# Division of the closing layer-norm tiles between ScalarE and VectorE, with its semaphores and output DMAs

A Trainium2 kernel in raw Bass, reviewed for correctness before it was run.

## The reference

~~~python
import numpy as np
import jax
import jax.numpy as jnp
def _softmax(x, axis=-1):
    return jax.nn.softmax(x, axis=axis)
def _gelu(x):
    return jax.nn.gelu(x, approximate=True)
def _silu(x):
    return jax.nn.silu(x)
def _sigmoid(x):
    return jax.nn.sigmoid(x)
def _layernorm(x, axis=-1, eps=1e-05):
    m = jnp.mean(x, axis=axis, keepdims=True)
    v = jnp.var(x, axis=axis, keepdims=True)
    return (x - m) / jnp.sqrt(v + eps)
def _scatter_add(tgt, idx, src, axis=0):
    return tgt.at[idx].add(src)
def _segment_sum(src, seg, n):
    return jax.ops.segment_sum(src, seg, n)
kernel_name = 'mk_decoder_postln_d1_seqx_r4_52bafe'
def setup_inputs(seed: int=0):
    np.random.seed(seed)
    _w = jnp.asarray
    def _rec_inputs():
        import jax
        import jax.numpy as jnp
        _rk = jax.random.key(seed)
        x = -0.0002928 + 1 * jax.random.normal(jax.random.fold_in(_rk, 1), (2, 1024, 256), jnp.float32)
        _lenS = 1024 - jax.random.randint(jax.random.fold_in(_rk, 7), (2,), 0, max(1, 1024 // 4) + 1, jnp.int32)
        _lenS2 = 64 - jax.random.randint(jax.random.fold_in(_rk, 8), (2,), 0, max(1, 64 // 4) + 1, jnp.int32)
        _ctx_1024P = jax.random.normal(jax.random.fold_in(_rk, 11), (2, 16, 256), jnp.float32)
        _ctx_1024c = jax.random.dirichlet(jax.random.fold_in(_rk, 511), 0.3 * jnp.ones((16,), jnp.float32), (2, 64))
        _ctx_1024t = jnp.einsum('bsk,bkd->bsd', _ctx_1024c, _ctx_1024P)
        _ctx_1024t = _ctx_1024t * jax.lax.rsqrt(jnp.mean(jnp.square(_ctx_1024t)) + 1e-12) * 0.953939
        ctx_1024 = 4.13588e-05 + 0.999923 * (_ctx_1024t + 0.3 * jax.random.normal(jax.random.fold_in(_rk, 611), (2, 64, 256), jnp.float32))
        return (x, ctx_1024)
    x, ctx_1024 = _rec_inputs()
    def _L0_attn_setup():
        import jax, jax.numpy as jnp
        import numpy as np
        B, T, D_MODEL, D_STATE = (8, 512, 256, 64)
        key = jax.random.key(seed)
        ks = jax.random.split(key, 10)
        def lecun(k, shape):
            fan_in = shape[0]
            return jax.random.normal(k, shape, dtype=jnp.float32) / jnp.sqrt(jnp.float32(fan_in))
        return {'x': jax.random.normal(ks[0], (B, T, D_MODEL), dtype=jnp.float32), 'W_in': lecun(ks[1], (D_MODEL, D_STATE)), 'b_in': jnp.zeros((D_STATE,), dtype=jnp.float32), 'W_gate': lecun(ks[2], (D_MODEL, D_MODEL)), 'b_gate': jnp.zeros((D_MODEL,), dtype=jnp.float32), 'W_out': lecun(ks[3], (D_MODEL, D_MODEL)), 'b_out': jnp.zeros((D_MODEL,), dtype=jnp.float32), 'A': lecun(ks[4], (D_STATE, D_STATE)) * 0.1, 'Bm': lecun(ks[5], (D_STATE, D_STATE)), 'C': lecun(ks[6], (D_MODEL, D_STATE)), 'D': lecun(ks[7], (D_MODEL, D_STATE))}
    _L0_attn_all = _L0_attn_setup()
    _L0_attn_in = {k: v for k, v in _L0_attn_all.items() if k in ('W_in', 'b_in', 'W_gate', 'b_gate', 'W_out', 'b_out', 'A', 'Bm', 'C', 'D')}
    del _L0_attn_all
    def _L0_xattn_setup():
        import jax, jax.numpy as jnp
        import numpy as np
        import math
        EMBED_DIM = 256
        NUM_HEADS = 16
        D_K = EMBED_DIM // NUM_HEADS
        B, S_DEC, S_ENC = (4, 256, 512)
        key = jax.random.key(seed)
        ks = jax.random.split(key, 12)
        s = 1.0 / math.sqrt(EMBED_DIM)
        return {'Q_decoder': jax.random.normal(ks[0], (B, S_DEC, EMBED_DIM), jnp.float32), 'K_encoder': jax.random.normal(ks[1], (B, S_ENC, EMBED_DIM), jnp.float32), 'V_encoder': jax.random.normal(ks[2], (B, S_ENC, EMBED_DIM), jnp.float32), 'Wq': jax.random.normal(ks[3], (EMBED_DIM, EMBED_DIM), jnp.float32) * s, 'bq': jnp.zeros((EMBED_DIM,), jnp.float32), 'Wk': jax.random.normal(ks[4], (EMBED_DIM, EMBED_DIM), jnp.float32) * s, 'bk': jnp.zeros((EMBED_DIM,), jnp.float32), 'Wv': jax.random.normal(ks[5], (EMBED_DIM, EMBED_DIM), jnp.float32) * s, 'bv': jnp.zeros((EMBED_DIM,), jnp.float32), 'Wo': jax.random.normal(ks[6], (EMBED_DIM, EMBED_DIM), jnp.float32) * s, 'bo': jnp.zeros((EMBED_DIM,), jnp.float32)}
    _L0_xattn_all = _L0_xattn_setup()
    _L0_xattn_in = {k: v for k, v in _L0_xattn_all.items() if k in ('Wq', 'bq', 'Wk', 'bk', 'Wv', 'bv', 'Wo', 'bo')}
    del _L0_xattn_all
    def _L0_ffn_setup():
        import jax, jax.numpy as jnp
        import numpy as np
        B, S, H = (4, 512, 256)
        E = 8
        GS = 2
        NG = E // GS
        F = int(H * 4 * (2.0 / 3.0))
        key = jax.random.key(seed)
        ks = jax.random.split(key, 7)
        sc_h = 1.0 / np.sqrt(H)
        sc_f = 1.0 / np.sqrt(F)
        return {'x': jax.random.normal(ks[0], (B, S, H), dtype=jnp.float32), 'Wr': jax.random.normal(ks[1], (H, E), dtype=jnp.float32) * sc_h, 'br': jnp.zeros((E,), dtype=jnp.float32), 'W_up': jax.random.normal(ks[2], (NG, H, F), dtype=jnp.float32) * sc_h, 'b_up': jax.random.normal(ks[3], (NG, F), dtype=jnp.float32) * 0.01, 'W_down': jax.random.normal(ks[4], (E, F, H), dtype=jnp.float32) * sc_f, 'b_down': jax.random.normal(ks[5], (E, H), dtype=jnp.float32) * 0.01}
    _L0_ffn_all = _L0_ffn_setup()
    _L0_ffn_in = {k: v for k, v in _L0_ffn_all.items() if k in ('Wr', 'br', 'W_up', 'b_up', 'W_down', 'b_down')}
    del _L0_ffn_all
    return {'x': x, 'ctx_1024': ctx_1024, 'L0_attn_W_in': _L0_attn_in['W_in'], 'L0_attn_b_in': _L0_attn_in['b_in'], 'L0_attn_W_gate': _L0_attn_in['W_gate'], 'L0_attn_b_gate': _L0_attn_in['b_gate'], 'L0_attn_W_out': _L0_attn_in['W_out'], 'L0_attn_b_out': _L0_attn_in['b_out'], 'L0_attn_A': _L0_attn_in['A'], 'L0_attn_Bm': _L0_attn_in['Bm'], 'L0_attn_C': _L0_attn_in['C'], 'L0_attn_D': _L0_attn_in['D'], 'L0_xattn_Wq': _L0_xattn_in['Wq'], 'L0_xattn_bq': _L0_xattn_in['bq'], 'L0_xattn_Wk': _L0_xattn_in['Wk'], 'L0_xattn_bk': _L0_xattn_in['bk'], 'L0_xattn_Wv': _L0_xattn_in['Wv'], 'L0_xattn_bv': _L0_xattn_in['bv'], 'L0_xattn_Wo': _L0_xattn_in['Wo'], 'L0_xattn_bo': _L0_xattn_in['bo'], 'L0_ffn_Wr': _L0_ffn_in['Wr'], 'L0_ffn_br': _L0_ffn_in['br'], 'L0_ffn_W_up': _L0_ffn_in['W_up'], 'L0_ffn_b_up': _L0_ffn_in['b_up'], 'L0_ffn_W_down': _L0_ffn_in['W_down'], 'L0_ffn_b_down': _L0_ffn_in['b_down']}
def reference(x, ctx_1024, L0_attn_W_in, L0_attn_b_in, L0_attn_W_gate, L0_attn_b_gate, L0_attn_W_out, L0_attn_b_out, L0_attn_A, L0_attn_Bm, L0_attn_C, L0_attn_D, L0_xattn_Wq, L0_xattn_bq, L0_xattn_Wk, L0_xattn_bk, L0_xattn_Wv, L0_xattn_bv, L0_xattn_Wo, L0_xattn_bo, L0_ffn_Wr, L0_ffn_br, L0_ffn_W_up, L0_ffn_b_up, L0_ffn_W_down, L0_ffn_b_down):
    import jax
    import jax.numpy as jnp
    def _L0_attn_ref(x, W_in, b_in, W_gate, b_gate, W_out, b_out, A, Bm, C, D):
        import jax, jax.numpy as jnp
        import numpy as np
        B, T, D_MODEL, D_STATE = (8, 512, 256, 64)
        u = x @ W_in + b_in
        gate = jax.nn.sigmoid(x @ W_gate + b_gate)
        u_t_first = jnp.swapaxes(u, 0, 1)
        h0 = jnp.zeros((x.shape[0], A.shape[0]), dtype=x.dtype)
        def step(h, u_t):
            h = h @ A + u_t @ Bm
            return (h, h)
        _, hs = jax.lax.scan(step, h0, u_t_first)
        hs = jnp.swapaxes(hs, 0, 1)
        y = jnp.einsum('btn,dn->btd', hs, C) + jnp.einsum('btn,dn->btd', u, D)
        y = y * gate
        return y @ W_out + b_out
    def _L0_xattn_ref(Q_decoder, K_encoder, V_encoder, Wq, bq, Wk, bk, Wv, bv, Wo, bo):
        import jax, jax.numpy as jnp
        import numpy as np
        import math
        EMBED_DIM = 256
        NUM_HEADS = 16
        D_K = EMBED_DIM // NUM_HEADS
        B, S_DEC, S_ENC = (4, 256, 512)
        b, sd, d = Q_decoder.shape
        se = K_encoder.shape[1]
        Q = (Q_decoder @ Wq + bq).reshape(b, sd, NUM_HEADS, D_K).transpose(0, 2, 1, 3)
        K = (K_encoder @ Wk + bk).reshape(b, se, NUM_HEADS, D_K).transpose(0, 2, 1, 3)
        V = (V_encoder @ Wv + bv).reshape(b, se, NUM_HEADS, D_K).transpose(0, 2, 1, 3)
        scores = jnp.einsum('bhqd,bhkd->bhqk', Q, K) / math.sqrt(D_K)
        attn = jax.nn.softmax(scores, axis=-1)
        out = jnp.einsum('bhqk,bhkd->bhqd', attn, V)
        out = out.transpose(0, 2, 1, 3).reshape(b, sd, d)
        return out @ Wo + bo
    def _L0_ffn_ref(x, Wr, br, W_up, b_up, W_down, b_down):
        import jax, jax.numpy as jnp
        import numpy as np
        B, S, H = (4, 512, 256)
        E = 8
        GS = 2
        NG = E // GS
        F = int(H * 4 * (2.0 / 3.0))
        b, s, h = x.shape
        n_tok = b * s
        k = n_tok // E
        xf = x.reshape(n_tok, h)
        logits = xf @ Wr + br
        Sm = jax.nn.softmax(logits, axis=-1)
        G_t, idx_t = jax.lax.top_k(Sm.T, k)
        G = G_t.T
        idx = idx_t.T
        tokens = xf[idx]
        group = jnp.arange(E) // GS
        Wu = W_up[group]
        bu = b_up[group]
        mid = jax.nn.silu(jnp.einsum('keh,ehf->kef', tokens, Wu) + bu)
        out = jnp.einsum('kef,efh->keh', mid, W_down) + b_down
        y = jnp.zeros_like(xf).at[idx].add(G[..., None] * out)
        return y.reshape(b, s, h)
    x = _layernorm(x + _L0_attn_ref(x, L0_attn_W_in, L0_attn_b_in, L0_attn_W_gate, L0_attn_b_gate, L0_attn_W_out, L0_attn_b_out, L0_attn_A, L0_attn_Bm, L0_attn_C, L0_attn_D), axis=-1)
    x = _layernorm(x + _L0_xattn_ref(x, ctx_1024, ctx_1024, L0_xattn_Wq, L0_xattn_bq, L0_xattn_Wk, L0_xattn_bk, L0_xattn_Wv, L0_xattn_bv, L0_xattn_Wo, L0_xattn_bo), axis=-1)
    x = _layernorm(x + _L0_ffn_ref(x, L0_ffn_Wr, L0_ffn_br, L0_ffn_W_up, L0_ffn_b_up, L0_ffn_W_down, L0_ffn_b_down), axis=-1)
    return x
_drawn_inputs = setup_inputs
def setup_inputs(seed=0):
    import zlib
    import numpy as np
    out = dict(_drawn_inputs(seed))
    spreads = {'L0_attn_b_in': (0.0, 0.1),
     'L0_attn_b_gate': (0.0, 0.378),
     'L0_attn_b_out': (0.0, 0.1),
     'L0_xattn_bq': (0.0, 0.1),
     'L0_xattn_bk': (0.0, 2.0),
     'L0_xattn_bv': (0.0, 0.1),
     'L0_xattn_bo': (0.0, 0.1),
     'L0_ffn_br': (0.0, 0.1)}
    factors = {'L0_ffn_b_up': 25.417, 'L0_ffn_b_down': 8.0}
    for name, (base, spread) in spreads.items():
        noise = np.random.default_rng([zlib.crc32(name.encode()), seed]).standard_normal(out[name].shape)
        drawn = base * np.exp(spread * noise) if base else spread * noise
        out[name] = jnp.asarray(drawn.astype(out[name].dtype))
    for name, factor in factors.items():
        out[name] = (out[name] * factor).astype(out[name].dtype)
    return out
~~~

## The kernel before

This version passed the check below.

Parts that the change does not touch are left out, as marked.

~~~python
from contextlib import ExitStack
import concourse.bass as bass
from concourse import mybir
def decoder_block(
    nc, x, ctx, w_in, b_in, w_gate, b_gate, w_out, b_out, a_mat, b_mat, c_mat, d_mat,
    wq, bq, wk, bk, wv, bv, wo, bo, wr, br, w_up, b_up, w_down, b_down, out,
):
    F32, F32R, BF16 = mybir.dt.float32, mybir.dt.float32r, mybir.dt.bfloat16
    F16 = mybir.dt.float16
    I32, U32 = mybir.dt.int32, mybir.dt.uint32
    I16 = mybir.dt.int16
    ALU, ACT, AX = mybir.AluOpType, mybir.ActivationFunctionType, mybir.AxisListType
    B, T, D = x.shape
    P = 128
    KC = D // P
    TOK = B * T
    L = 8
    CH = T // L
    NT = TOK // P
    NB = 4
    BLK = TOK // NB
    TPB = BLK // P
    NS = w_in.shape[1]
    SE = ctx.shape[1]
    DK = 16
    HD = D // DK
    PR = HD // 2
    E = wr.shape[1]
    TOP = TOK // E
    NG = w_up.shape[0]
    GS = E // NG
    F = w_up.shape[2]
    FC = -(-F // P)
    FP = FC * P
    FR = F - (FC - 1) * P
    assert 3 * FR + 2 == P
    RW = D + E
    EPS = 1e-5
    SCALE = DK ** -0.5
    ROUNDS = 15
    HIGH_ROUNDS = 7
    STEP = [2.0 ** (28 - 2 * r) for r in range(ROUNDS)]
    UNIT = [2.0 ** 16 if r < HIGH_ROUNDS else 1.0 for r in range(ROUNDS)]
    KQ = 3 * 32
    FAR = 4096
    PAIR = 2
    PAIRS = E // PAIR
    PR_ROWS = 16 * PAIR
    LAG = {"z1": -5, "mx": 2, "nmt": 6, "sc": 7}
    LOW_BY_DVE = 2
    EARLY_ROWS = 3
    LAST_THIRD = (8, 10, 12)
    SECOND_LATER = 2
    SECOND_BY_ACT = 9
    CENTRE_UNIT = -4
    TURN_UNIT = 5
    THROUGH_UNIT = 6
    LOGITS_LATER, TURN_LATER = 2, 3
    BIASED_AT = {18: 0, 23: 1}
    HALF = TPB // 2 * P
    HALVES = 2 * NB
    SUMS_AT = {TPB * n + 11: n for n in range(NB)}
    VALUES_AT, SPREAD_AT, Z2_AT = {}, {}, {}
    for k in range(HALVES):
        VALUES_AT.setdefault(TPB * (k // 2) + 11 + (k % 2 if k < HALVES - 1 else 0), []).append(k)
        SPREAD_AT.setdefault(TPB * (k // 2) + 12, []).append(k)
    for t in range(NT):
        Z2_AT.setdefault(25 + (t - (NT - TPB)) // 2 if t >= NT - TPB else 22 if t == 10 else t + 13, []).append(t)
    RAW_UNIT = NT + LAG["sc"]
    UNITS = range(LAG["z1"], max(Z2_AT) + 1)
    LEVELS = [1 << k for k in range(7)]
    SOFTMAX_AT = (slice(0, NT - TPB), slice(NT - TPB, NT))
    es = ExitStack()
    with es:
        def dram(name, shape):
            return nc.dram_tensor(name, shape, F32, kind="Internal").ap()
        routed = dram("routed_rows", (TOK, RW))
        summed = dram("summed_rows", (TOK, D))
        top = [16512]
        def place(name, shape, dt, at=None):
            size = 2 if dt in (BF16, F16, I16) else 4
            for s in shape[1:]:
                size *= s
            size = -(-size // 32) * 32
            if at is None:
                at = top[0]
# ... lines 87 to 142 left out
        LGT = place("LGT", [P, P], F32)
# ... lines 144 to 151 left out
        X = place("X", [P, NT, RW], F32)
# ... lines 153 to 155 left out
        XH = place("XH", [P, NB, KC, BLK], F32R)
        XL = place("XL", [P, NB, KC, BLK], F32R)
        QH = place("QH", [P, 2, KC, BLK], F32R, offset_of["XH"])
        QL = place("QL", [P, 2, KC, BLK], F32R, offset_of["XL"])
        HU = place("HU", [P, TOK], F32)
        NMT = place("NMT", [P, 2, BLK], F32R, offset_of["HU"])
# ... lines 162 to 164 left out
        G = place("G", [P, NB, KC, BLK], F32)
        QS = place("QS", [P, 2, PR, BLK], F32R)
        PT0 = place("PT0", [P, PR, BLK], F32)
        PT = [PT0, PT1]
        WIN = [place(n, [P, KC, P], F32R) for n in ("WINH", "WINL")]
        WG = [place(n, [P, KC, D], F32R) for n in ("WGH", "WGL")]
        WOUT = place("WOUT", [P, KC, D], F32)
        WQ = place("WQ", [P, KC, D], F32)
        WO = place("WO", [P, KC, RW], F32)
        W1 = place("W1", [P, D], F32)
        KS = place("KS", [P, PR, B, P], F32R)
        KM = place("KM", [P, B, KC, HD // KC, SE], F32R)
        VB = place("VB", [P, B, PR, 2, DK], F32)
        SUMW = place("SUMW", [P, PR * 34], F32)
        ATT = place("ATT", [P, 4, KC, HALF], F32)
        PW = place("PW", [NS, L + 1, NS], F32, offset_of["ATT"])
        PB = place("PB", [NS, 6, NS], F32, end_of["PW"])
        TW = place("TW", [NS, 9, NS], F32)
        HS = place("HS", [NS, B, CH + 1], F32)
        NMF = place("NMF", [P, TPB, HD], F32)
        NMS = place("NMS", [P, 2, TPB, PR, 2, 2], F32R)
        REC = place("REC", [P, 2, P], F32, offset_of["W1"])
        assert end_of["REC"] <= end_of["W1"]
        SEL = place("SEL", [32, PR, P], F32R)
        SPREAD = place("SPREAD", [P, TPB, KC, P], F32, offset_of["SEL"])
        assert end_of["SPREAD"] <= end_of["SEL"]
        VAL = place("VAL", [P, 2, KC, HALF], F32, end_of["NMT"])
# ... lines 192 to 218 left out
        kf_s = staged("kf_s", [P, KC, B, 2, SE])
        kh_s = staged("kh_s", [P, KC, B, 2, SE], F32R)
        kl_s = staged("kl_s", [P, KC, B, 2, SE], F32R)
        sel_s = staged("sel_s", [32, PR, 2, SE])
        top[0] = PHASE3
        idx = place("idx", [P, NT], I32)
        WUR = place("WUR", [P, 2, KC, FP], F32)
        WDR = place("WDR", [P, 2, FC, D], F32)
        XG = place("XG", [P, NT, RW], F32)
        assert end_of["WDR"] <= offset_of["X1_2"]
        FTH = place("FTH", [P, 4, KC, TOP], F32R, offset_of["X"])
        FTL = place("FTL", [P, 4, KC, TOP], F32R, end_of["FTH"])
        ML = place("ML", [P, 4, FC, TOP], F32R)
        MH = place("MH", [P, 4, FC, TOP], F32R)
        OHH = place("OHH", [P, PAIRS, NT, 16, PAIR], F16, offset_of["MH"] + 2 * FC * TOP * 4)
        OHL = place("OHL", [P, PAIRS, NT, 16, PAIR], F16, end_of["OHH"])
        OHT = place("OHT", [P, PAIRS, NT, 16, PAIR], F16, end_of["OHL"])
        token_b = place("token_b", [P, NT, PR_ROWS], F16, offset_of["MH"] + FC * TOP * 4)
        assert end_of["OHT"] <= end_of["MH"]
        WUH = place("WUH", [P, 2, KC, FP], F32R)
        WUL = place("WUL", [P, 2, KC, FP], F32R)
        WDH = place("WDH", [P, 3, FC, D], F32R)
        WDL = place("WDL", [P, 3, FC, D], F32R)
        OUT = place("OUT", [P, 4, D], F32)
        Y = place("Y", [P, NT, D], F32)
        ROWS = [place("ROWS0", [P, TOK], F32R, offset_of["WUR"]), place("ROWS1", [P, TOK], F32R)]
        row_id = place("row_id", [P, TOK], I32, offset_of["Y"])
        own_row = place("own_row", [P, 2], F32)
        OUTH = place("OUTH", [P, 2, D], F32R, end_of["ROWS0"])
        OUTL = place("OUTL", [P, 2, D], F32R, end_of["OUTH"])
        BY_PE = 4
        assert end_of["OUTL"] <= end_of["WUR"]
        LAST_GROUPS = ((0, 4), (4, 4), (8, 4), (12, 2), (14, 2))
        LAST_BY_ACT = 3
        top[0] = offset_of["ML"]
        bits = place("bits", [P, 2, P], I32)
        HV = place("HV", [P, P], F32)
        LV = place("LV", [P, P], F32)
        left = place("left", [P, 2, P], F32)
        junk = place("junk", [P, 2, P], BF16)
        junk_a = place("junk_a", [P, P], BF16)
        junk_n = place("junk_n", [P, 3], BF16)
        back = place("back", [P, ROUNDS], F32)
        high_end = place("high_end", [P, 1], F32)
        low_part = place("low_part", [P, 1], F32)
        cnt = place("cnt", [P, ROUNDS, 3], BF16)
        low_end = place("low_end", [P, 1], I32)
        thr_i = place("thr_i", [P, 1], I32)
        rt = place("rt", [P, E], F32)
        gt = place("gt", [P, E, NT], BF16)
        ge = place("ge", [P, E, NT], BF16)
        eq = place("eq", [P, E, NT], BF16)
        cig = place("cig", [P, E, NT], BF16)
        cie = place("cie", [P, E * B, NT // B], BF16)
        slot_g = place("slot_g", [P, E, NT], F32)
        slot = place("slot", [P, NT, E], I16)
        digits = place("digits", [P, 2, NT, E], I16)
        lh = place("lh", [PR_ROWS, PAIRS, PAIR, 8, 16], F16)
        assert top[0] <= end_of["ML"]
        bank = [es.enter_context(nc.psum_tensor(f"bank{k}", [P, 512], F32)) for k in range(8)]
        step_table = bank[7][:, 256:256 + 8 * ROUNDS].rearrange("p (r j) -> p r j", j=8)
        high_part = bank[7][:, 384:385].bitcast(I32)
        low_bits = bank[7][:, 0:P]
        ident_e = bank[7][:, 392:392 + E]
        def sem(name):
            return es.enter_context(nc.semaphore(name))
        filled = [sem(f"filled{k}") for k in range(8)]
        moved = [sem(f"moved{k}") for k in range(8)]
        def live(g, stage):
# ... lines 288 to 303 left out
        POWERS = [1 << k for k in range(9)]
# ... lines 305 to 318 left out
        CARRY_GATES = {0: [(0, 0)], 1: [(0, 1)], 3: [(1, 0)], 4: [(1, 1)], 5: [(2, 0)], 6: [(2, 1)]}
        TABLES_AT = {11: (0, 1), 12: (3,), 18: (2,), 23: (8, 9)}
        TABLES_FIRST = {19: (4, 5), 20: (6, 7)}
        GATE_UNITS = {-1: (4, 5), 2: (6,), 3: (7,)}
        GATE_BANKS = (2, 3, 5, 4, 2, 3, 4, 5)
        Y_BANKS = ((2, 3), (2, 3), (4, 5), (4, 5))
        Q_BANK = 1
        POWER_AT = {j: POWERS[4 + j] for j in range(L // 2)}
        POWER_LAST = 0
# ... lines 328 to 331 left out
        KT_AT = {0: 0, 1: 1}
        V_LEVEL = 2
# ... lines 334 to 346 left out
        Y_UNIT = {2: 1, 3: 5}
# ... lines 348 to 405 left out
        FPAIRS = FC // 2
# ... lines 407 to 418 left out
        UP_BANKS = (0, 1, 2, 7)
# ... lines 420 to 475 left out
        KS_IN = 16 * 3 * (PR // KC)
        ln_stats, ln_var, ln_pool, ln_scale = sem("ln_stats"), sem("ln_var"), sem("ln_pool"), sem("ln_scale")
        ln3_shift, ln1_out, ln2_out, ln2_shift = sem("ln3_shift"), sem("ln1_out"), sem("ln2_out"), sem("ln2_shift")
        ln3_out, ln3_out_dve, ln3_root = sem("ln3_out"), sem("ln3_out_dve"), sem("ln3_root")
        step_made = sem("step_made")
        q_hi, qs_in = sem("q_hi"), [sem("qs_in0"), sem("qs_in1")]
# ... lines 482 to 508 left out
        def chain(eng, s):
            count = [0]
            def link(ins):
                count[0] += 1
                ins.then_inc(s, 1)
                eng.wait_ge(s, count[0])
            return link
        block = es.enter_context(nc.Block())
# ... lines 517 to 519 left out
        def _(sp):
# ... lines 521 to 601 left out
                sp.dma_start(WDR[:, e % 2, 0:FC - 1, :],
                             w_down[e, 0:full, :].rearrange("(c p) n -> p c n", p=P))\
                    .then_inc(wd_in[e % 2], 16)
                for k in range(3):
                    sp.dma_start(WDR[FR * k:FR * k + FR, e % 2, FC - 1, :], w_down[e, full:F, :])\
                        .then_inc(wd_in[e % 2], 16)
                sp.dma_start(WDR[3 * FR:P, e % 2, FC - 1, :], b_down[e:e + 1, :].to_broadcast([2, D]))\
                    .then_inc(wd_in[e % 2], 16)
            load_up(0)
            load_down(0)
            load_down(1)
            load_up(1)
            sp.wait_ge(ln2_out, NT)
            for b in range(B):
                sp.dma_start(by_tiles(summed)[:, b], X[:, NT // B * b:NT // B * (b + 1), 0:D]).then_inc(summed_out, 16)
            sp.wait_ge(routed_made, 1)
            for b in range(B):
                sp.dma_start(by_tiles(routed)[:, b], X[:, NT // B * b:NT // B * (b + 1), :]).then_inc(routed_out, 16)
            load_down(2)
            for g in range(2, NG):
                load_up(g)
                load_down(2 * g - 1)
                load_down(2 * g)
            load_down(E - 1)
            for e in range(E - 1):
                sp.wait_ge(scattered[e], 32)
            ys = summed.rearrange("(p i) d -> p i d", p=P)
            for q in (0, 1, 2, 4, 3, 5, 6, 7):
                sp.dma_start(Y[:, 2 * q:2 * q + 2, :], ys[:, 2 * q:2 * q + 2, :]).then_inc(y_in[q], 16)
            os_ = out.rearrange("b t d -> (b t) d").rearrange("(p i) d -> p i d", p=P)
            by_act = LAST_GROUPS[LAST_BY_ACT][0]
            for q in range(NT // 2):
                if 2 * q + 2 == by_act:
                    continue
                if 2 * q < by_act:
                    sp.wait_ge(ln3_out, 2 * q + 2)
                else:
                    sp.wait_ge(ln3_out_dve, 2 * q + 2 - by_act)
                sp.dma_start(os_[:, 2 * q:2 * q + 2, :], Y[:, 2 * q:2 * q + 2, :]).then_inc(y_out, 16)
            sp.wait_ge(y_out, 8 * NT)
            sp.wait_ge(summed_out, 16 * B)
            sp.wait_ge(routed_out, 16 * B)
        @block.gpsimd
        def _(pool):
            link = chain(pool, pool_step)
            pool.memset(win_s[:, :, 0:NS], 0.0).then_inc(win_zero, 1)
            pool.wait_ge(win_zero, 1)
            pool.memset(ones_b[:], 1.0).then_inc(ones_made, 1)
            link(pool.memset(ident[:], 0.0))
            pool.affine_select(out=ident[:], in_=ident[:], compare_op=ALU.not_equal, fill=1.0,
                               base=0, pattern=[[-1, P]], channel_multiplier=1).then_inc(ident_made, 1)
            pool.wait_ge(ident_made, 1)
            link(pool.memset(mx_s[NS:P, 0:NS], 0.0))
            pool.tensor_copy(mx_s[NS:P, NS:P], ident[NS:P, NS:P]).then_inc(mx_made, 1)
            pool.wait_ge(mx_made, 1)
            link(pool.memset(HU[0:NS, :].rearrange("p (b i c) -> p b i c", b=B, i=L)[:, :, 0, :], 0.0))
            pool.memset(HS[:, :, 0:1], 0.0).then_inc(starts_zero, 1)
            pool.wait_ge(starts_zero, 1)
            link(pool.memset(neg_half[:], -0.5))
            link(pool.memset(eps_c[:], EPS))
            link(pool.iota(pidx[:], pattern=[[0, 1]], base=0, channel_multiplier=1))
            link(pool.iota(col_i[:], pattern=[[1, P]], base=0, channel_multiplier=0))
            link(pool.iota(tok_i[:], pattern=[[0, B], [1, NT // B]], base=0, channel_multiplier=0))
            for j, f in enumerate((-1.0, -1.0, -1.0, -2.0, -1.0, 2.25, 0.0, 0.0)):
                link(pool.memset(steps[:, 0, j:j + 1], f * STEP[0]))
            link(pool.memset(first[:], UNIT[0] / 2 - 3 * STEP[0]))
            link(pool.memset(low_count[:], 0.0))
            link(pool.memset(low_count[:, 2:3], (P * NT - 2 * TOP + TOP) / 16.0))
            link(pool.memset(reset_g[:], 1.0))
            link(pool.memset(reset_g[:, :, 0:1], 0.0))
            link(pool.memset(reset_e[:], 1.0))
            link(pool.memset(reset_e[:, :, 0:1], 0.0))
# ... lines 674 to 728 left out
            for i in range(TPB):
# ... lines 730 to 732 left out
                last.then_inc(spread_made, 1)
            def scale(k, width=1, shifted=True):
                at = slice(k, k + width)
                pool.wait_ge(ln_var, k + width)
# ... lines 737 to 751 left out
            for g in UNITS:
# ... lines 753 to 766 left out
                if late and late[0] >= NT - TPB:
                    scale(norm_at[2, late[0]], len(late), shifted=False)
                else:
                    for t in late:
                        scale(norm_at[2, t], shifted=False)
                for t in late:
                    if 0 <= t - SECOND_LATER < SECOND_BY_ACT:
# ... lines 774 to 817 left out
        def _(act):
# ... lines 819 to 897 left out
            gate_out(3)
            def normalise(which, t):
                k = norm_at[which, t]
                act.wait_ge(*((ln_scale, t + 1) if which == 1 else (ln3_shift, t // 4 + 1)))
                r = Y[:, t, :] if which == 3 else X[:, t, 0:D]
                act.activation(r, added(t) if which == 3 else r, ACT.Identity, bias=shift[:, k:k + 1], scale=rstd[:, k:k + 1])\
                    .then_inc(ln1_out if which == 1 else ln3_out, 1)
            def exps(m, j):
                if j == 0 and m == 0:
# ... lines 907 to 948 left out
            for g in UNITS:
# ... lines 950 to 957 left out
                if live(g - 1, "z1"):
                    normalise(1, g - 1 - LAG["z1"])
                for q in GATE_UNITS.get(g, ()):
                    gate_out(q)
# ... lines 962 to 1076 left out
                    if e == 0:
                        wait_filled(act, "first_rows")
                        act.activation(FTH[:, 0, :, 0:P], bank_of("first_rows")[:, 0:TOP].rearrange("p (c n) -> p c n", c=KC),
                                       ACT.Copy).then_inc(fth_made, 1)
                    wait_filled(act, step)
                    if e >= 4:
                        wait_filled(act, ("up", e - 4, FPAIRS - 1))
                    got = bank_of(step)[:, :].rearrange("p (c n) -> p c n", c=KC)
                    at = slice(P if e == 0 else 0, TOP)
                    act.activation(FTH[:, e % 4, :, at], got[:, :, at], ACT.Copy).then_inc(fth_made, 1)
                if step[0] == "up":
                    middle_high(*step[1:])
                    if step[2] == 0 and 3 <= e + 1 < E:
                        down_high(e + 1)
                    if step[2] == 1 and e % GS == 0 and 2 <= e // GS + 1 < NG:
                        up_high(e // GS + 1)
            for h in range(2):
                wait_filled(act, ("dn", E - 1, h))
                act.activation(OUTH[:, h], bank[3 + h][:, 0:D], ACT.Copy, scale=XG[:, NT - 2 + h, D + E - 1:D + E])\
                    .then_inc(outh_made, 1)
            act.activation(warm[:], half_mask[:, 0:1], ACT.Sqrt)
            def root(group):
                t0, count = LAST_GROUPS[group]
                at = slice(2 * NT + t0, 2 * NT + t0 + count)
                act.wait_ge(ln_var, 2 * NT + t0 + count)
                act.activation(var_eps[:, at].unsqueeze(2), mean_var[:, at, 1:2], ACT.Sqrt, bias=eps_c[:, 0:1])\
                    .then_inc(ln3_root, 1)
            def normalise_group(group):
                t0, count = LAST_GROUPS[group]
                for t in range(t0, t0 + count):
                    normalise(3, t)
            root(0)
            normalise_group(0)
            root(1)
            normalise_group(1)
            root(2)
            for t in range(*LAST_THIRD[:2]):
                normalise(3, t)
            root(3)
            root(4)
            for t in range(*LAST_THIRD[1:]):
                normalise(3, t)
            q = LAST_GROUPS[LAST_BY_ACT][0] // 2 - 1
            act.wait_ge(ln3_out, 2 * q + 2)
            act.dma_start(out.rearrange("b t d -> (b t) d").rearrange("(p i) d -> p i d", p=P)[:, 2 * q:2 * q + 2, :],
                          Y[:, 2 * q:2 * q + 2, :]).then_inc(y_out, 16)
        @block.tensor
        def _(pe):
            order = [0] * 8
            def turn(name):
                k, u = turn_of[name]
                assert order[k] == u, name
                order[k] += 1
                if u:
                    pe.wait_ge(moved[k], u)
                return bank[k]
            def split_matmuls(o, pairs):
                last, n = None, 0
                for (ah, al), (bh, bl) in pairs:
                    for a, b in ((ah, bh), (ah, bl), (al, bh)):
                        last = pe.matmul(o, a, b, start=(n == 0), stop=(n == 3 * len(pairs) - 1))
                        n += 1
                return last
            def both(w, *at):
                return tuple(x[at] for x in w)
            def keep_busy(b, n):
                for _ in range(n):
                    pe.matmul(bank[b][:, :], ones_b[:], ones_b[:].unsqueeze(1).to_broadcast([P, 4, P]),
                              start=True, stop=True)
            ALLP = slice(None)
            def power(m):
                l = POWERS.index(m)
                o = turn(("pw", m))
                width = m if m <= L // 2 else 1
                pe.wait_ge(tw1_made, 1)
                if m > 1:
                    wait_moved(pe, ("tw", m // 2))
                    wait_moved(pe, ("pw", m // 2))
                rhs = PW[:, 1:m + 1, :] if m < L else (PW[:, L, :] if m == L else PB[:, l - 4, :])
                own = PW[:, m, :] if m <= L else PB[:, l - 4, :]
                if m == 1:
                    pe.matmul(o[:, 0:NS], mx_s[0:NS, :], rhs, start=True, stop=True).then_inc(filled[4], 1)
                else:
                    pe.matmul(o[0:NS, 0:width * NS], TW[:, l, :], rhs, start=True, stop=True).then_inc(filled[4], 1)
                if m < 256:
                    o = turn(("tw", m))
                    pe.matmul(o[NS:P, 0:NS], own, TW[:, l, :], start=True, stop=True).then_inc(filled[5], 1)
            def x_transposed(n):
                pe.wait_ge(x_in[n], 16)
# ... lines 1166 to 1202 left out
            def output_weight():
                o = turn("w1")
                wait_moved(pe, "cd")
                pe.wait_ge(mx_made, 1)
                pe.matmul(o[:, 0:D], mx_s[:], cdt_s[:], start=True, stop=True).then_inc(filled[3], 1)
            hu4 = HU[:].rearrange("p (b i c) -> p b i c", b=B, i=L)
            for n in range(NB):
# ... lines 1210 to 1222 left out
            def step_inputs(j):
                o = turn(("step", j))
                if j > 1:
                    pe.wait_ge(odd_out, j - 1)
                pe.matmul(o[:, 0:B * CH], zb_s[NS:P, :], hu4[NS:P, :, 2 * j + 1, :], start=True, stop=False)
            step_inputs(0)
            for j in range(L // 2):
                if j:
                    wait_moved(pe, ("step", j - 1))
                pe.matmul(bank_of(("step", j))[:, 0:B * CH], ab2_s[:], hu4[:, :, 2 * j, :], start=False, stop=True)\
                    .then_inc(sem_filled(("step", j)), 1)
                if j + 1 < L // 2:
# ... lines 1235 to 1240 left out
            for k, d in enumerate(LEVELS):
# ... lines 1242 to 1251 left out
                for b in range(B):
                    last = pe.matmul(o[b * NS:(b + 1) * NS, 0:CH - d], own, HS[:, b, 1:1 + CH - d], start=True, stop=True)
                last.then_inc(sem_filled(("carry", k)), 1)
                if k == POWER_LAST:
# ... lines 1256 to 1275 left out
            for q in range(4):
                o = turn(("cor", q))
                if q == 0:
                    last = pe.matmul(o[0:NS, 0:B * CH], PW[:, 1, :], HS[:, :, 0:CH], start=True, stop=True)
                else:
                    last = pe.matmul(o[:, 0:B * CH], PW[:, 2 * q:2 * q + 2, :].rearrange("p i n -> p (i n)"),
                                     HS[:, :, 0:CH], start=True, stop=True)
                last.then_inc(sem_filled(("cor", q)), 1)
            wait_moved(pe, "w1")
# ... lines 1285 to 1287 left out
            def state_output(n):
# ... lines 1289 to 1291 left out
                for c in range(KC):
                    o = turn(("y", n, c))
                    pe.matmul(o[:, :], W1[:, c * P:(c + 1) * P], HU[:, n * BLK:(n + 1) * BLK], start=True, stop=True)\
                        .then_inc(sem_filled(("y", n, c)), 1)
            state_output(0)
# ... lines 1297 to 1322 left out
            def high_scores(t):
# ... lines 1324 to 1326 left out
                for c in range(KC):
                    if s == 0:
                        pe.wait_ge(q_hi, KC * n + c + 1)
                    for b in range(2):
                        o = turn(("mx", t, b)) if c == 0 else bank_of(("mx", t, b))
                        rows = slice(64 * b, 64 * b + 64)
                        last = pe.matmul(o[:, c * HALF:(c + 1) * HALF], QH[rows, n % 2, c, s * P:(s + 1) * P],
                                         KM[rows, n // 2, c, TPB * b:TPB * b + TPB].rearrange("p h k -> p (h k)"),
                                         start=True, stop=True)
                        if c == KC - 1:
                            last.then_inc(sem_filled(("mx", t, b)), 1)
# ... lines 1338 to 1344 left out
            def scores(m, j):
# ... lines 1346 to 1354 left out
                o = turn(("sc", m, j))
                pe.matmul(o[:, :], KS[:, j, m // 2, :], QS[:, r, j, :], start=True, stop=True)\
                    .then_inc(sem_filled(("sc", m, j)), 1)
            def probability_sums(n):
# ... lines 1359 to 1368 left out
            def weighted(k):
                n, half = k // 2, k % 2
                o = turn(("val", k))
                for c in range(KC):
                    for i in range(TPB):
                        last = pe.matmul(o[32 * i:32 * i + 32, c * HALF:(c + 1) * HALF],
                                         VB[:, n // 2, TPB * c + i].rearrange("p h d -> p (h d)"),
                                         PT[n % 2][:, TPB * c + i, half * HALF:(half + 1) * HALF], start=True, stop=True)
                last.then_inc(sem_filled(("val", k)), 1)
            def sums_spread(n):
# ... lines 1379 to 1382 left out
                for c in range(KC):
                    for i in range(2):
                        at = c * HALF + i * P
                        for half in range(2):
                            rows = slice(64 * half, 64 * half + 64)
                            last = pe.matmul(o[half][:, at:at + P], SPREAD[rows, 2 * half + i, c], REC[rows, n % 2],
                                             start=True, stop=True)
                            if (c, i) == (KC - 1, 1):
                                last.then_inc(sem_filled(("spread", 2 * n + half)), 1)
# ... lines 1392 to 1490 left out
            for r in range(ROUNDS):
                o = turn(("tot", r))
                pe.matmul(o[:, 0:3], same_expert[:], low_count[:], start=True, stop=False)
                pe.wait_ge(cnt_act, r + 1)
                pe.wait_ge(cnt_made, r + 1)
                pe.matmul(o[:, 0:3], same_expert[:], cnt[:, r, :], start=False, stop=True)\
                    .then_inc(sem_filled(("tot", r)), 1)
            pe.wait_ge(rt_made, 1)
            o = turn("thr")
            pe.matmul(o[:, 0:E], ones_f[:], rt[:], start=True, stop=True).then_inc(filled[3], 1)
            pe.wait_ge(above_in, 1)
            rows_g = cig[:, :, NT - 1:NT].to_broadcast([P, E, NT])
            rows_e = cie[:, :, NT // B - 1:NT // B].to_broadcast([P, E * B, NT // B])
            flat = lambda t: t[:].rearrange("p e t -> p (e t)")
            o = turn("pg")
            pe.matmul(o[:, 0:P], before_b[:], rows_g, start=True, stop=False)
            pe.matmul(o[:, 0:P], taken_b[:], flat(gt), start=False, stop=False)
            pe.matmul(o[:, 0:P], ident_b[:], flat(cig), start=False, stop=True).then_inc(filled[4], 1)
            o = turn("pe")
            pe.matmul(o[:, 0:P], ones_b[:], rows_g, start=True, stop=False)
            pe.wait_ge(equal_in, 1)
            pe.matmul(o[:, 0:P], taken_b[:], flat(eq), start=False, stop=False)
            pe.wait_ge(equal_in, 2)
            pe.matmul(o[:, 0:P], before_b[:], rows_e, start=False, stop=False)
            second = o[:, 0:P].rearrange("p (e b j) -> p e b j", e=E, b=B)[:, :, 1, :]
            first_rows = cie[:].rearrange("p (e b) j -> p e b j", b=B)[:, :, 0, NT // B - 1:NT // B]
            pe.matmul(second, ones_b[:], first_rows.to_broadcast([P, E, NT // B]), start=False, stop=False)
            pe.matmul(o[:, 0:P], ident_b[:], flat(cie), start=False, stop=True).then_inc(filled[5], 1)
            def slot_numbers(k):
                o = turn(("ids", k))
# ... lines 1521 to 1583 left out
            def down(e):
                pe.wait_ge(wd_hi, e + 1)
                wait_down_low(pe, e)
                for h, p in ((0, 0), (1, 0), (0, 1), (0, 2), (1, 1), (1, 2)):
# ... lines 1588 to 1591 left out
                    for f in range(2 * p, 2 * p + 2):
                        if f < FC - 1:
                            for k, (a, b) in enumerate(((MH, WDH), (MH, WDL), (ML, WDH))):
                                pe.matmul(o[:, 0:D], a[:, e % 4, f, cols], b[:, e % 3, f],
                                          start=(f == 0 and k == 0), stop=False)
                        else:
                            pe.matmul(o[:, 0:D], ML[:, e % 4, f, cols], WDL[:, e % 3, f], start=False, stop=True)\
                                .then_inc(filled[3 + h], 1)
            for kind, *at in expert_steps:
# ... lines 1601 to 1605 left out
            def row_products(q, h):
                o = turn(("sum", q)) if h == 0 else bank_of(("sum", q))
                for i in range(2):
                    at = slice(i * D, (i + 1) * D)
                    t = slice((2 * q + i) * P, (2 * q + i + 1) * P)
                    pe.matmul(o[:, at], ROWS[h][:, t], OUTH[:, h], start=(h == 0 and i == 0), stop=False)
                    last = pe.matmul(o[:, at], ROWS[h][:, t], OUTL[:, h], start=False, stop=(h == 1 and i == 1 and q < BY_PE))
                if h == 1 and q < BY_PE:
                    last.then_inc(sem_filled(("sum", q)), 1)
            def loaded_sum(q):
                pe.wait_ge(y_in[q], 16)
                for i in range(2):
                    last = pe.matmul(bank_of(("sum", q))[:, i * D:(i + 1) * D], ident[:], Y[:, 2 * q + i, :],
                                     start=False, stop=(i == 1))
                last.then_inc(sem_filled(("sum", q)), 1)
            pe.wait_ge(rows_made, 2)
# ... lines 1622 to 1633 left out
        def _(dve):
# ... lines 1635 to 1787 left out
            def maxima(t, b):
                name = ("mx", t, b)
                wait_filled(dve, name)
                to = NMF[:, t % 2, :].rearrange("p (c b h) -> p c b h", c=KC, b=2)[:, :, b, :]
                dve.tensor_reduce(to, bank_of(name)[:].rearrange("p (c h k) -> p c h k", c=KC, k=SE), AX.X, ALU.max,
                                  negate=True).then_inc(sem_moved(name), 1)
            def by_pair(t):
                return NMF[:, t % 2, :].rearrange("p (j h) -> p j h", h=2)
# ... lines 1796 to 1829 left out
            LATE = NT - TPB
            def largest(part):
                at = SOFTMAX_AT[part]
                dve.wait_ge(biased_made, NB - 1 + part)
                link(dve.tensor_reduce(mxl[:, at], lgt[:, at], AX.X, ALU.max))
                dve.tensor_tensor(lm[:, at], lgt[:, at], mxl[:, at].unsqueeze(2).to_broadcast([P, at.stop - at.start, E]),
                                  ALU.subtract).then_inc(lm_made, 1)
# ... lines 1837 to 1930 left out
            for r in range(ROUNDS):
# ... lines 1932 to 1945 left out
                if r == HIGH_ROUNDS:
                    link(dve.tensor_reduce(high_end[:], back[:, 0:HIGH_ROUNDS], AX.X, ALU.add, negate=True))
                    dve.tensor_copy(high_part, high_end[:])
                if r == ROUNDS - 1:
# ... lines 1950 to 2081 left out
                            .then_inc(rows_made, 1)
                if step[0] == "dn" and e < E - 1:
                    experts_out(e)
            for h in range(2):
                dve.wait_ge(outh_made, h + 1)
                dve.scalar_tensor_tensor(OUTL[:, h], bank[3 + h][:, 0:D], XG[:, NT - 2 + h, D + E - 1:D + E],
                                         OUTH[:, h].bitcast(F32), ALU.mult, ALU.subtract).then_inc(moved[3 + h], 1)
            def last_sum(q):
                if q < BY_PE:
                    dve.wait_ge(y_in[q], 16)
                    wait_filled(dve, ("sum", q))
                    r = Y[:, 2 * q:2 * q + 2, :].rearrange("p t d -> p (t d)")
                    dve.tensor_tensor(r, bank_of(("sum", q))[:], r, ALU.add).then_inc(sem_moved(("sum", q)), 1)
            def last_statistics(q):
                last_sum(q)
                if q:
                    mean_variance(3, 2 * q - 1)
                if q < BY_PE:
                    wait_moved(dve, ("sum", q))
                else:
                    wait_filled(dve, ("sum", q))
                for t in (2 * q, 2 * q + 1):
                    dve.bn_stats(bn6[:, 2 * NT + t, :], added(t)).then_inc(ln_stats, 1)
                mean_variance(3, 2 * q)
            def last_scale(group, shifted):
                t0, count = LAST_GROUPS[group]
                at = slice(2 * NT + t0, 2 * NT + t0 + count)
                dve.wait_ge(ln3_root, group + 1)
                link(dve.reciprocal(rstd[:, at], var_eps[:, at]))
                if shifted:
                    dve.scalar_tensor_tensor(shift[:, at].unsqueeze(2), mean_var[:, at, 0:1], -1.0,
                                             rstd[:, at].unsqueeze(2), ALU.mult, ALU.mult).then_inc(ln3_shift, 1)
            def last_normalise(group):
                t0, count = LAST_GROUPS[group]
                for t in range(t0, t0 + count):
                    k = 2 * NT + t
                    dve.tensor_scalar(Y[:, t, :], added(t), mean_var[:, k, 0:1], rstd[:, k:k + 1],
                                      ALU.subtract, ALU.mult).then_inc(ln3_out_dve, 1)
            for q in range(3):
                last_statistics(q)
            last_scale(0, True)
            last_statistics(3)
            last_statistics(4)
            last_scale(1, True)
            last_statistics(5)
            last_statistics(6)
            last_scale(2, True)
            last_statistics(7)
            mean_variance(3, NT - 1)
            last_scale(3, False)
            last_normalise(3)
            last_scale(4, False)
            last_normalise(4)
_INPUTS = ["x", "ctx_1024", "L0_attn_W_in", "L0_attn_b_in", "L0_attn_W_gate", "L0_attn_b_gate", "L0_attn_W_out",
           "L0_attn_b_out", "L0_attn_A", "L0_attn_Bm", "L0_attn_C", "L0_attn_D", "L0_xattn_Wq", "L0_xattn_bq",
           "L0_xattn_Wk", "L0_xattn_bk", "L0_xattn_Wv", "L0_xattn_bv", "L0_xattn_Wo", "L0_xattn_bo", "L0_ffn_Wr",
           "L0_ffn_br", "L0_ffn_W_up", "L0_ffn_b_up", "L0_ffn_W_down", "L0_ffn_b_down"]
def kernel(**inputs):
    import numpy as np
    from concourse import bacc
    from concourse.bass_utils import run_bass_kernel_spmd
    nc = bacc.Bacc("TRN2", target_bir_lowering=False, num_devices=1)
    arrays, args = {}, []
    for name in _INPUTS:
        a = np.ascontiguousarray(inputs[name])
        arrays[f"in_{name}"] = a
        args.append(nc.dram_tensor(f"in_{name}", a.shape, mybir.dt.from_np(a.dtype), kind="ExternalInput").ap())
    out = nc.dram_tensor("out", arrays["in_x"].shape, mybir.dt.float32, kind="ExternalOutput").ap()
    decoder_block(nc, *args, out)
    return run_bass_kernel_spmd(nc, [arrays], core_ids=[0]).results[0]["out"]
~~~

## The change

The tail of the kernel normalises sixteen token tiles and stores them. This version gives ScalarE thirteen tiles instead of twelve and leaves VectorE the last three, so that the two engines finish closer together. VectorE now also produces the shift for the group holding tiles 12 and 13. ScalarE's square roots are interleaved differently with its normalisations, so that VectorE gets root(2) and root(3) earlier. The store waits are rewritten around the new boundary `LAST_BY_DVE = 13`.

~~~diff
--- before.py
+++ after.py
@@ -48,9 +48,8 @@
     PR_ROWS = 16 * PAIR
     LAG = {"z1": -5, "mx": 2, "nmt": 6, "sc": 7}
     LOW_BY_DVE = 2
     EARLY_ROWS = 3
-    LAST_THIRD = (8, 10, 12)
     SECOND_LATER = 2
     SECOND_BY_ACT = 9
     CENTRE_UNIT = -4
     TURN_UNIT = 5
@@ -249,8 +248,9 @@
         BY_PE = 4
         assert end_of["OUTL"] <= end_of["WUR"]
         LAST_GROUPS = ((0, 4), (4, 4), (8, 4), (12, 2), (14, 2))
         LAST_BY_ACT = 3
+        LAST_BY_DVE = 13
         top[0] = offset_of["ML"]
         bits = place("bits", [P, 2, P], I32)
         HV = place("HV", [P, P], F32)
         LV = place("LV", [P, P], F32)
@@ -632,12 +632,11 @@
             by_act = LAST_GROUPS[LAST_BY_ACT][0]
             for q in range(NT // 2):
                 if 2 * q + 2 == by_act:
                     continue
-                if 2 * q < by_act:
-                    sp.wait_ge(ln3_out, 2 * q + 2)
-                else:
-                    sp.wait_ge(ln3_out_dve, 2 * q + 2 - by_act)
+                sp.wait_ge(ln3_out, min(2 * q + 2, LAST_BY_DVE))
+                if 2 * q + 2 > LAST_BY_DVE:
+                    sp.wait_ge(ln3_out_dve, 2 * q + 2 - LAST_BY_DVE)
                 sp.dma_start(os_[:, 2 * q:2 * q + 2, :], Y[:, 2 * q:2 * q + 2, :]).then_inc(y_out, 16)
             sp.wait_ge(y_out, 8 * NT)
             sp.wait_ge(summed_out, 16 * B)
             sp.wait_ge(routed_out, 16 * B)
@@ -1107,18 +1106,20 @@
                     normalise(3, t)
             root(0)
             normalise_group(0)
             root(1)
-            normalise_group(1)
+            for t in range(4, 6):
+                normalise(3, t)
             root(2)
-            for t in range(*LAST_THIRD[:2]):
+            for t in range(6, 9):
                 normalise(3, t)
             root(3)
+            normalise(3, 9)
             root(4)
-            for t in range(*LAST_THIRD[1:]):
+            for t in range(10, 13):
                 normalise(3, t)
             q = LAST_GROUPS[LAST_BY_ACT][0] // 2 - 1
-            act.wait_ge(ln3_out, 2 * q + 2)
+            act.wait_ge(ln3_out, LAST_BY_DVE)
             act.dma_start(out.rearrange("b t d -> (b t) d").rearrange("(p i) d -> p i d", p=P)[:, 2 * q:2 * q + 2, :],
                           Y[:, 2 * q:2 * q + 2, :]).then_inc(y_out, 16)
         @block.tensor
         def _(pe):
@@ -2112,9 +2113,9 @@
                     dve.scalar_tensor_tensor(shift[:, at].unsqueeze(2), mean_var[:, at, 0:1], -1.0,
                                              rstd[:, at].unsqueeze(2), ALU.mult, ALU.mult).then_inc(ln3_shift, 1)
             def last_normalise(group):
                 t0, count = LAST_GROUPS[group]
-                for t in range(t0, t0 + count):
+                for t in range(max(t0, LAST_BY_DVE), t0 + count):
                     k = 2 * NT + t
                     dve.tensor_scalar(Y[:, t, :], added(t), mean_var[:, k, 0:1], rstd[:, k:k + 1],
                                       ALU.subtract, ALU.mult).then_inc(ln3_out_dve, 1)
             for q in range(3):
@@ -2127,9 +2128,9 @@
             last_statistics(6)
             last_scale(2, True)
             last_statistics(7)
             mean_variance(3, NT - 1)
-            last_scale(3, False)
+            last_scale(3, True)
             last_normalise(3)
             last_scale(4, False)
             last_normalise(4)
 _INPUTS = ["x", "ctx_1024", "L0_attn_W_in", "L0_attn_b_in", "L0_attn_W_gate", "L0_attn_b_gate", "L0_attn_W_out",
~~~

## The check

The check is the build for the chip, then a run in the instruction-level simulator with its race detector on. The run must end, and the outputs must be finite and agree with the reference within bounds. The ways it can end:

A. it passes
B. a data race: two accesses to the same memory (SBUF, PSUM or DRAM) that nothing orders, a PSUM bank conflict among them
C. a semaphore race: a wait that different increments can meet, or an increment or clear that is not ordered with a wait and can change what the wait sees
D. deadlock or hang: instructions wait on each other for ever, whether the build finds the cycle, the simulator stops, or the run times out
E. NaN or inf turns up in an output or on the way
F. wrong values: finite, but they differ from the reference by more than the check allows
G. a read of memory that was never written or still holds another tile's data, or an access out of bounds
H. the build refuses the kernel: no space, an operand or instruction that the hardware rules do not allow, or a check of the builder such as low-precision accumulation
I. the chip stops the program with an error

## The review, before the run

Constants: NT is 16, D is 256 and `BY_PE` is 4. `LAST_GROUPS` covers tiles 0-3, 4-7, 8-11, 12-13 and 14-15. ScalarE now normalises tiles 0-12 and VectorE tiles 13-15.

**Deadlock.** ScalarE runs root(0), tiles 0-3, root(1), 4-5, root(2), 6-8, root(3), 9, root(4), 10-12.
- Before `last_scale(0)`, (1) and (2), VectorE has finished the variances of 5, 9 and 13 tiles. The roots ask for 4, 8 and 12.
- All 16 variances are finished before `last_scale(3, True)`, which covers root(3) at 14 and root(4) at 16.
- Tiles 4-7 need `ln3_shift` 2, tiles 8-11 need 3, and tile 12 needs 12 // 4 + 1 = 4.
- The fourth increment comes from `last_scale(3, True)`. It needs only root(3), which ScalarE issues after tile 8. No cycle is found.

**Semaphore counts.**
- `ln3_out` reaches 13, all from ScalarE in order. `ln3_out_dve` reaches 3, because `range(max(t0, LAST_BY_DVE), t0 + count)` gives 13, then 14 and 15.
- SP waits for 2, 4, 6, 8 and 10 on the first five stores.
- For q=6 it waits for 13 and 1, and for q=7 for 13 and 3. These cover tiles 12-15.
- The skipped pair, tiles 10-11, is stored by ScalarE after `act.wait_ge(ln3_out, LAST_BY_DVE)`, which is sufficient.
- Eight stores give `y_out` 128, equal to `8 * NT`. Safe.

**rstd, shift, mean_var.** `link` makes VectorE wait for the reciprocal before it computes the shift. ScalarE's `ln3_shift` wait covers both operands for tile 12. Root(3) waited on `ln_var`, so `mean_var` is complete when the shift reads it. VectorE's tile 13 reads the same `rstd` after that wait. Safe.

**Y[:, 12, :].** TensorE reads it in `loaded_sum(6)`. VectorE waits for that sum in `last_statistics(6)`, and ScalarE then waits for VectorE's shift. ScalarE's overwrite is ordered after the load and the matmul. Safe.

**Numerics.** `rstd * x - mean * rstd` is the form already used for tiles 0-11. No new dtype, shape or allocation appears, and both uses of `LAST_THIRD` in view are replaced.

**PSUM, the doubtful place.** For q >= `BY_PE`, `loaded_sum` adds Y into the bank. `last_statistics` then waits only on filled and reads `added(t)`. The definition of `added` is not shown, but this use implies that tiles 8-15 are read from `bank_of(("sum", t // 2))`.

Each such bank holds two tiles, written at `slice(i * D, (i + 1) * D)`. Two times 256 fp32 values is the whole 2 KiB bank. Tiles 12 and 13 therefore share the bank of q=6.

The old boundary at 12 was even, so each bank was normalised by one engine. The boundary at 13 cuts a bank in half. ScalarE reads columns 0-255 through `normalise(3, t)` for tile 12. VectorE reads columns 256-511 through `dve.tensor_scalar(Y[:, t, :], added(t), ...)` for tile 13, over the same 128 partitions.

Both follow the fourth `ln3_shift` increment, but nothing orders them against each other. VectorE goes straight to tile 13 without waiting on `ln3_out`. ScalarE's tile 12 waits only for the shift, which precedes VectorE's tile 13.

The Trainium skill, page "PSUM — Partial Sum Buffer", says that ScalarE and VectorE must not be on one bank and quadrant at once. It includes two reads of disjoint columns in that.

By estimate VectorE reaches tile 13 a few hundred nanoseconds after root(3). ScalarE still has tile 9, root(4) and tiles 10-11 before tile 12, so an overlap in time is unlikely. A detector that judges by order would still report the pair. One that needs a write, or real overlap, would let it pass.

This shared bank deserves the least trust. A wait by either engine on the other's read, or an even boundary, would close it.

Chances: A 41%, B 51%, C 2%, D 2%, E 0.5%, F 1%, G 1%, H 1%, I 0.5%.

Forecast: B.

## The result

The version failed with a data race.

~~~text
PsumBankConflict: PSUM bank conflict (core 0): Activation READ(bank5) and the earlier DVE READ(bank5) both use PSUM bank 5, partitions 0-31, and nothing orders them: the earlier instruction is DVE instruction #517 and engine Activation is only synchronized with DVE instructions through #516. Two engines may not access one 2048-byte PSUM bank within the same 32-partition quadrant at the same time, reads included and whether or not their bytes overlap (here partitions 0-127 on DVE and 0-127 on Activation): the bank is one single-ported RAM per partition and the hardware does not arbitrate. On trn2 the NEFF runs to completion and NRT reports TRAINIUM_NC_ERROR_TYPE_PSUM_COLLISION (NRT_EXEC_COMPLETED_WITH_ERR, code 1004), a colliding read can return corrupted data and a colliding Activation or DVE write is mostly dropped; measured for every pairing of a PE write, an Activation read or write and a DVE read or write in one block, clean across quadrants and across banks. Order the two with a semaphore wait, or put them on different banks. (neuron-cc's scheduler fences such pairs, in a pass concourse does not run; Tile serializes the accesses to each PSUM bank.)
Prior Instruction I-4682 : DVE TensorScalarPtr out=[dt.float32@Y_187_set+3328:[[4096, 128], [1, 256]]] in=[dt.float32@bank5_set+256:[[512, 128], [1, 256]], dt.float32@mean_var_100_set+90:[[96, 128], [1, 1]], dt.float32@rstd_104_set+45:[[48, 128], [1, 1]]] op0=AluOpType.subtract reverse0=False op1=AluOpType.mult reverse1=False apply_transpose=False is_tensor_scalar_addr=False is_scalar_tensor_tensor=False is_tensor_tensor_scan=False negate_second_output=False  update:S[ln3_out_dve]++1
Current Instruction I-1542 : ACT Activation wait:S[ln3_shift]>=4 out=[dt.float32@Y_187_set+3072:[[4096, 128], [1, 256]]] in=[dt.float32@bank5_set:[[512, 128], [1, 256]], dt.float32@shift_105_set+44:[[48, 128], [1, 1]], dt.float32@rstd_104_set+44:[[48, 128], [1, 1]], 0] func=ActivationFunctionType.Identity  update:S[ln3_out]++1
~~~

## The repair

A later version passed the same check. Against the failing version:

~~~diff
--- before.py
+++ after.py
@@ -1109,20 +1109,22 @@
             root(1)
             for t in range(4, 6):
                 normalise(3, t)
             root(2)
             for t in range(6, 9):
                 normalise(3, t)
             root(3)
             normalise(3, 9)
             root(4)
-            for t in range(10, 13):
+            for t in range(10, LAST_BY_DVE - 1):
                 normalise(3, t)
+            act.wait_ge(ln3_out_dve, 1)
+            normalise(3, LAST_BY_DVE - 1)
             q = LAST_GROUPS[LAST_BY_ACT][0] // 2 - 1
             act.wait_ge(ln3_out, LAST_BY_DVE)
             act.dma_start(out.rearrange("b t d -> (b t) d").rearrange("(p i) d -> p i d", p=P)[:, 2 * q:2 * q + 2, :],
                           Y[:, 2 * q:2 * q + 2, :]).then_inc(y_out, 16)
         @block.tensor
         def _(pe):
             order = [0] * 8
             def turn(name):
                 k, u = turn_of[name]
~~~

## Why

The fault comes from moving the boundary between ScalarE and VectorE from tile 12 to tile 13. From tile 8 on, the sum of a token tile stays in PSUM, two tiles to a bank. `loaded_sum` and `row_products` write the pair at `slice(i * D, (i + 1) * D)`, and two times 256 fp32 values fill a 2 KiB bank. An even boundary gives each bank to one normalising engine. A boundary of 13 splits the bank that holds tiles 12 and 13.

The message names that pair, as its offsets show:
- Y has 16 × 256 = 4096 elements per partition. The VectorE output `Y_187_set+3328` is 13 × 256, tile 13. The ScalarE output `Y_187_set+3072` is 12 × 256, tile 12.
- VectorE reads `bank5_set+256` and ScalarE reads `bank5_set`. These are the two halves of one bank, over the same 128 partitions.
- `rstd_104_set+45` and `+44` are 2 × 16 + 13 and 2 × 16 + 12.

The order that exists stops one instruction short. On VectorE, `last_scale(3, True)` ends with the fourth `ln3_shift` increment, and `last_normalise(3)` follows with only tile 13 in it. On ScalarE, tile 12 waits for `S[ln3_shift]>=4`.

That wait proves VectorE finished the shift, not the read that follows it. This fits "only synchronized with DVE instructions through #516" against #517 for the read. The message does not say what #516 is; the code order makes it the shift instruction.

Nothing holds VectorE back either. Tile 13 has no wait on `ln3_out`. So the two reads of bank 5 could occur in either order or together. In the simulated run the VectorE read came first.

The repair adds `act.wait_ge(ln3_out_dve, 1)` before tile 12. The first increment of `ln3_out_dve` is tile 13's own `.then_inc(ln3_out_dve, 1)`, because `range(max(t0, LAST_BY_DVE), t0 + count)` begins at 13. It is attached to the reading instruction, so ScalarE's read of tile 12 from bank 5 starts only after that read is complete. This is a real order between the engines, so it cures the fault and does not merely quiet the detector.

The wait adds no deadlock. VectorE's tile 13 needs `ln3_root` 4, from root(3), which ScalarE issues before tile 9 and therefore before the new wait. The wait on `ln3_root` 5 in `last_scale(4, False)` stands after tile 13 on VectorE, and root(4) also comes before the new wait on ScalarE.

The rest of the repair only makes room for that wait. `range(10, LAST_BY_DVE - 1)` covers tiles 10 and 11, and `normalise(3, LAST_BY_DVE - 1)` is tile 12, the same tiles in the same order. The counts in `ln3_out` and the store waits are unchanged.

The other lines of the change are not at fault. The store waits, the interleaving of the roots and `last_scale(3, True)` all remain in the version that passed.

The evidence does not settle whether the two reads overlapped in time. The message says that nothing orders them, not that they met. An even boundary would also remove the shared bank: the version before, with its boundary at 12, passed. Having VectorE's tile 13 wait for ScalarE's tile 12 instead should do as well (not run).

## On a chip

It can do harm on a chip: by the Trainium skill, page "PSUM — Partial Sum Buffer", simultaneous ScalarE and VectorE reads of one bank and quadrant raise `PSUM_COLLISION`, the run ends with status 1004, and colliding reads mostly return wrong data, even at disjoint columns. Whether these two reads would overlap at this kernel's timing is not shown; nothing in the failing code keeps them apart.

## The review in hindsight

The forecast was right, and the message bears out the place it named. The deciding step was to put the new boundary against the bank layout: "The old boundary at 12 was even, so each bank was normalised by one engine. The boundary at 13 cuts a bank in half." It then looked for an order and found that tile 12 waits only for the shift, "which precedes VectorE's tile 13". The engine and instruction numbers in the message say the same.

It also worked out, without seeing the definition of `added`, that tile 13 is read from PSUM. The operand `bank5_set+256` confirms it.

One weak point is the 41% left on passing. It rested on a detector that might need a write or a real overlap, although the skill page it cited counts read against read as a collision. The timing estimate, "a few hundred nanoseconds", had no figures behind it and, as the review itself allowed, did not bear on whether the reads were ordered.

## What to carry to other kernels

When work is redistributed between ScalarE and VectorE, check the new boundary against the PSUM banks as well as the tiles: if two tiles share a bank, an odd split puts two engines on it. Disjoint columns and read-only access do not make the pair safe. A wait on a producer's semaphore does not order what that producer does after that increment, so look at the next instruction on that engine that touches the same bank. Attach the ordering increment to the bank access itself and wait for it on the other engine: `ln3_out_dve` was already attached that way, and the repair adds the wait.
